# A change to a kernel

A Trainium2 kernel in raw Bass. Each change is traced through the code before it is run; then its result is given, and at the end why.

## The inputs

From the reference program:

~~~python
kernel_name = 'mk_adaln_ffn_d4_seqx_r8_e23ee9'
~~~

The reference program's inputs, by name, type and shape:

~~~text
x: float32 [128, 32, 512]
cond_128: float32 [128, 128]
fside_S_0: float32 [32]
L0_cond_weight: float32 [32, 8, 9]
L0_cond_c_weight: float32 [32, 128]
L0_ffn_inter_w: float32 [512, 2048]
L0_ffn_inter_b: float32 [2048]
L0_ffn_output_w: float32 [2048, 512]
L0_ffn_output_b: float32 [512]
L1_cond_W0: float32 [128, 128]
L1_cond_b0: float32 [128]
L1_cond_W1: float32 [128, 128]
L1_cond_b1: float32 [128]
L1_cond_W2: float32 [128, 8]
L1_cond_b2: float32 [8]
L1_cond_weight: float32 [8, 32, 32, 1]
L1_cond_bias_k: float32 [8, 32]
L1_ffn_w_gate: float32 [8, 170, 64]
L1_ffn_w_up: float32 [8, 170, 64]
L1_ffn_w_down: float32 [8, 64, 170]
L2_cond_W0: float32 [128, 128]
L2_cond_b0: float32 [128]
L2_cond_W1: float32 [128, 128]
L2_cond_b1: float32 [128]
L2_cond_W2: float32 [128, 8]
L2_cond_b2: float32 [8]
L2_cond_weight: float32 [8, 32, 32, 1]
L2_cond_bias_k: float32 [8, 32]
L2_ffn_base_W: float32 [512, 512]
L2_ffn_base_b: float32 [512]
L2_ffn_router_W: float32 [15, 512]
L2_ffn_router_b: float32 [15]
L2_ffn_A: float32 [8, 16, 512]
L2_ffn_B: float32 [8, 512, 16]
L2_ffn_expert_map: int32 [15]
L3_cond_W0: float32 [128, 128]
L3_cond_b0: float32 [128]
L3_cond_W1: float32 [128, 128]
L3_cond_b1: float32 [128]
L3_cond_W2: float32 [128, 8]
L3_cond_b2: float32 [8]
L3_cond_weight: float32 [8, 32, 32, 1]
L3_cond_bias_k: float32 [8, 32]
L3_ffn_w_gate: float32 [256, 512]
L3_ffn_s_wgate: float32 [256]
L3_ffn_w_up: float32 [256, 512]
L3_ffn_s_wup: float32 [256]
L3_ffn_w_down: float32 [512, 256]
L3_ffn_s_wdown: float32 [512]
L3_ffn_inv_gate: float32 [512]
L3_ffn_inv_up: float32 [512]
L3_ffn_inv_inter: float32 [256]
~~~

## The kernel

This version passes the check below. Parts that the changes do not touch are left out, as marked.

~~~python
from contextlib import ExitStack
import numpy as np
import concourse.bass as bass
from concourse import mybir
P = 128
F32 = mybir.dt.float32
F16 = mybir.dt.float16
BF16 = mybir.dt.bfloat16
I32 = mybir.dt.int32
ACT = mybir.ActivationFunctionType
ALU = mybir.AluOpType
AX = mybir.AxisListType
B, C, D = 128, 32, 512
# ... lines 14 to 16 left out
GT = 4
GR = GT * P
GROUPS = TILES // GT
PAIRS = GROUPS // 2
KD = D // P
TAPS, CGRP = 9, 8
# ... lines 23 to 26 left out
HK = 8
OH = 170
OD = D // HK
# ... lines 30 to 34 left out
SM = NE * RK + NR
I3 = 256
QMAX = 127.0
WS = 256.0
MAGIC = 1.5 * 2.0 ** 23
TRIPLES = [(1, 2, 3), (1, 4, 5), (1, 7, 6), (2, 4, 6), (2, 5, 7), (3, 4, 7), (3, 6, 5)]
def octonion_table():
# ... lines 42 to 49 left out
    part = np.abs(s).argmax(2)
    sign = s.sum(2)
    return [[int(v) for v in r] for r in part], [[int(v) for v in r] for r in sign]
PART, SIGN = octonion_table()
# ... lines 54 to 57 left out
def allocate_held(nc, tail, front):
    h = Held()
    def sb(name, shape, dt, ctx=tail):
        return ctx.enter_context(nc.sbuf_tensor(name, shape, dt))
    h.base = [sb(f"base_{s}", [P, KD, D + SM], F16) for s in ("high", "low")]
    h.loraB = [sb(f"lora_b_{s}", [P, D], F16) for s in ("high", "low")]
# ... lines 64 to 66 left out
    h.gu = sb("gate_up", [P, KD, 2 * I3], BF16)
    h.dn = sb("down", [P, I3 // P, D], BF16)
# ... lines 69 to 75 left out
    h.conv = [sb(f"conv_{s}", [P, TAPS, P], F16, front) for s in ("high", "low")]
    h.w1 = [sb(f"w1_{s}", [P, KD, F0], F16, front) for s in ("high", "low")]
    h.w2 = [sb(f"w2_{s}", [P, F0C, D], F16, front) for s in ("high", "low")]
    h.b1 = sb("b1", [P, F0C], F32, front)
    h.b2 = sb("b2_rows", [P, D], F32, front)
    h.gate = sb("oct_gate", [P, KD, F1], F16, front)
    h.up = sb("oct_up", [P, KD, F1], F16, front)
    h.down = sb("oct_down", [P, F1C, D], F16, front)
    h.tern = sb("oct_scales", [P, 3], F32, front)
    h.mix = [nc.dram_tensor(f"mix_{s}", [3, B, C * C], F16).ap() for s in ("high", "low")]
    h.bias = nc.dram_tensor("cond_bias", [4, ROWS], F32).ap()
# ... lines 87 to 99 stand in the diff
            return ctx.enter_context(nc.sbuf_tensor(name, shape, dt))
        def sem(name):
            return ctx.enter_context(nc.semaphore(name))
        bank = [ctx.enter_context(nc.psum_tensor(f"prep_bank{n}", [P, 512], F32)) for n in range(BANKS)]
# ... lines 104 to 112 stand in the diff
        ones = sb("ones", [P, P], F32)
        sums = sb("abs_sums", [P, 6], F32)
        half = sb("halves", [P, 6], F32)
        emb = sb("emb", [P, P], F32)
        embT = sb("embT", [P, P], F32)
        mw0, mw1 = sb("mlp_w0", [P, 3, P], F32), sb("mlp_w1", [P, 3, P], F32)
        mb0, mb1 = sb("mlp_b0", [P, 3], F32), sb("mlp_b1", [P, 3], F32)
        mw2, mb2 = sb("mlp_w2", [P, 3, HK], F32), sb("mlp_b2", [P, 3, HK], F32)
        h1, h2 = sb("mlp_h1", [P, 3, P], F32), sb("mlp_h2", [P, 3, P], F32)
        att = sb("att", [P, 3, C], F32)
        attT = sb("attT", [P, P], F32)
        top = sb("att_top", [P, 3], F32)
        total = sb("att_total", [P, 3], F32)
        mixw = sb("mix_weights", [P, C * C], F32)
        mixbk = sb("mix_biases", [P, C], F32)
        mixed = [sb(f"mixed_{s}", [P, C * C], F16) for s in ("high", "low")]
        mixedb = sb("mixed_bias", [P, 3, C], F32)
        parts2 = [sb(f"mixed_bias2_{s}", [P, C], F16) for s in ("high", "low")]
        base_b = sb("base_b_rows", [P, D], F32)
        base_high = sb("base_b_high", [P, D], F16)
        cw, cwT = sb("cw", [C, P], F32), sb("cwT", [P, C], F32)
        fside = sb("fside_rows", [P, C], F32)
# ... lines 135 to 143 stand in the diff
        s_high = sem("s_high")
        s_att, s_exp = sem("s_att"), sem("s_exp")
# ... lines 146 to 157 stand in the diff
            n = ITEM[name]
            eng.wait_ge(s_slot[n % SLOTS], 16 * sum(LOADS.get(ITEMS[m], 1) for m in range(n % SLOTS, n + 1, SLOTS)))
        def slot(name):
            return stage[:, ITEM[name] % SLOTS, :]
        def fill_free(pe, name):
            m = FILL[name]
            if m >= BANKS:
                pe.wait_ge(s_free[m % BANKS], m // BANKS)
        def bank_of(name):
            return bank[FILL[name] % BANKS]
        def full(eng, name):
            eng.wait_ge(s_full, FILL[name] + 1)
        def free(ins, name):
            ins.then_inc(s_free[FILL[name] % BANKS], 1)
        def been_read(eng, name):
            m = FILL[name]
            eng.wait_ge(s_free[m % BANKS], m // BANKS + 1)
        pieces = {i: [] for i in range(HK)}
# ... lines 176 to 180 left out
                    lo += k
        beside = [
            ("A", bank_of("A")[:, :].rearrange("p (c e) -> p c e", c=KD), [t[:, :, D:D + P] for t in h.base]),
            ("router", bank_of("router")[:, 0:KD * NR].rearrange("p (c e) -> p c e", c=KD),
# ... lines 185 to 192 stand in the diff
            (h.b2[:, :], a["L0_ffn_output_b"].partition_broadcast(P)),
            (base_b[:, :], a["L2_ffn_base_b"].partition_broadcast(P)),
            (h.router_b[:, :], a["L2_ffn_router_b"].partition_broadcast(P)),
            (emap[:, :], a["L2_ffn_expert_map"].partition_broadcast(P)),
            (h.inv_gate[:, :], a["L3_ffn_inv_gate"].partition_broadcast(P)),
            (h.inv_up[:, :], a["L3_ffn_inv_up"].partition_broadcast(P)),
            (h.inv_inter[:, :], a["L3_ffn_inv_inter"].partition_broadcast(P)),
            (h.s_gu[:, 0:I3], a["L3_ffn_s_wgate"].partition_broadcast(P)),
            (h.s_gu[:, I3:2 * I3], a["L3_ffn_s_wup"].partition_broadcast(P)),
            (h.s_dn[:, :], a["L3_ffn_s_wdown"].partition_broadcast(P)),
# ... lines 203 to 228 stand in the diff
                elif name.startswith("w2_"):
                    src = a["L0_ffn_output_w"].rearrange("(c a p) d -> c p a d", c=KD, p=P)[c]
                    sp.dma_start(dst.rearrange("p (a d) -> p a d", d=D), src).then_inc(done, 16)
                elif name in ("gate", "up"):
                    src = a["L1_ffn_w_" + name].rearrange("j o d -> o j d")
                    for lo, hi, at in ((0, P, 0), (P, OH, 1024)):
                        for twin in range(2):
                            v = dst[0:hi - lo, at:at + 1024].rearrange("p (j w d) -> p j w d", j=HK, w=2)
                            sp.dma_start(v[:, :, twin, :], src[lo:hi]).then_inc(done, 16)
                elif name == "tdown":
                    v = dst[0:OD, 0:HK * OH].rearrange("p (j f) -> p j f", j=HK)
                    sp.dma_start(v, a["L1_ffn_w_down"].rearrange("j o f -> o j f")).then_inc(done, 16)
# ... lines 241 to 248 left out
                elif name == "dn_A_router":
                    sp.dma_start(dst[:, 0:1024].rearrange("p (c d) -> p c d", d=I3),
                                 a["L3_ffn_w_down"].rearrange("(c p) d -> p c d", p=P)).then_inc(done, 16)
                    sp.dma_start(dst[:, 1024:1536], a["L2_ffn_A"].rearrange("e r d -> (e r) d")).then_inc(done, 16)
                    sp.dma_start(dst[0:NR, 1536:2048], a["L2_ffn_router_W"]).then_inc(done, 16)
                else:
# ... lines 255 to 272 stand in the diff
                                            bias=mb0[:, l:l + 1])
            free(last, "h1")
            full(act, "h2")
            for l in range(3):
                last = nc.scalar.activation(h2[:, l, :], bank_of("h2")[:, l * P:(l + 1) * P], ACT.Gelu,
                                            bias=mb1[:, l:l + 1])
# ... lines 279 to 295 stand in the diff
            act.dma_start(h.bias[0].rearrange("(b o) -> b o", o=C), ctxb[:, :]).then_inc(s_biasout, 16)
            for l in range(3):
                act.dma_start(h.bias[l + 1].rearrange("(b o) -> b o", o=C), mixedb[:, l, :]).then_inc(s_biasout, 16)
# ... lines 299 to 328 stand in the diff
            for c in range(KD):
                full(act, f"gu{c}")
                free(nc.scalar.copy(h.gu[:, c, :], bank_of(f"gu{c}")[:, :]), f"gu{c}")
            for c in range(I3 // P):
                full(act, f"dn{c}")
                free(nc.scalar.copy(h.dn[:, c, :], bank_of(f"dn{c}")[:, :]), f"dn{c}")
            for name, v, outs in beside:
                full(act, name)
# ... lines 337 to 342 stand in the diff
            def link(ins):
                steps[0] += 1
                ins.then_inc(s_pool, 1)
                pool.wait_ge(s_pool, steps[0])
# ... lines 347 to 351 left out
            link(nc.gpsimd.affine_select(out=h.identf[:, :], in_=ones[:, :], compare_op=ALU.is_equal, fill=0.0,
                                         base=0, pattern=[[-1, P]], channel_multiplier=1))
            link(nc.gpsimd.tensor_copy(h.identb[:, :], h.identf[:, :]))
            v = tapmask[:, :].rearrange("p (q c) -> p q c", c=CGRP)
            link(nc.gpsimd.affine_select(out=v, in_=v, compare_op=ALU.is_ge, fill=0.0, base=0,
# ... lines 357 to 396 stand in the diff
                    tapin[:, k, :].rearrange("p (q c) -> p q c", c=CGRP),
                    v[:, k, :].unsqueeze(1).to_broadcast([P, P // CGRP, CGRP]),
                    tapmask[:, :].rearrange("p (q c) -> p q c", c=CGRP), ALU.mult)
            last.then_inc(s_tapin, 1)
            nc.vector.tensor_scalar(h.base_rows[0:1, :], base_b[0:1, :], WS, None, ALU.mult)
# ... lines 402 to 429 stand in the diff
            been_read(dve, "mixb1")
            link(nc.vector.tensor_copy(parts2[0][:, :], mixedb[:, 1, :]))
            nc.vector.tensor_tensor(parts2[1][:, :], mixedb[:, 1, :], parts2[0][:, :], ALU.subtract
                                    ).then_inc(s_parts2, 1)
            full(dve, "cwT")
# ... lines 435 to 551 stand in the diff
                        out = bank_of(f"T{m}{g}")
                        fill_free(pe, f"T{m}{g}")
                        for jj in range(min(3, HK - 3 * g)):
# ... lines 555 to 559 left out
                        last.then_inc(s_full, 1)
                else:
                    for n, (lo, hi) in enumerate(((0, P), (P, OH))):
                        fill_free(pe, f"T2{n}")
                        for j in range(HK):
# ... lines 565 to 570 stand in the diff
                for c in range(kinds):
                    fill_free(pe, f"{name}{c}")
                    for o in range(4):
                        last = nc.tensor.transpose(bank_of(f"{name}{c}")[:, o * P:(o + 1) * P],
                                                   v[:, o, c * P:(c + 1) * P], ident[:, :])
                    last.then_inc(s_full, 1)
            loaded(pe, "dn_A_router")
            w = slot("dn_A_router")
            for c in range(I3 // P):
# ... lines 580 to 583 left out
                last.then_inc(s_full, 1)
            fill_free(pe, "A")
            for c in range(KD):
                last = nc.tensor.transpose(bank_of("A")[:, c * P:(c + 1) * P], w[:, 1024 + c * P:1024 + (c + 1) * P],
                                           ident[:, :])
            last.then_inc(s_full, 1)
            fill_free(pe, "router")
            for c in range(KD):
                last = nc.tensor.transpose(bank_of("router")[:, c * NR:(c + 1) * NR],
                                           w[0:NR, 1536 + c * P:1536 + (c + 1) * P], ident[0:NR, 0:NR])
            last.then_inc(s_full, 1)
# ... lines 595 to 597 left out
                last = nc.tensor.transpose(bank_of("B")[:, c * P:(c + 1) * P], slot("B")[:, c * P:(c + 1) * P],
                                           ident[:, :])
            last.then_inc(s_full, 1)
# ... lines 601 to 605 left out
def front_layers(nc, a, h):
    with ExitStack() as ctx:
        def sb(name, shape, dt):
            return ctx.enter_context(nc.sbuf_tensor(name, shape, dt))
        def sem(name):
            return ctx.enter_context(nc.semaphore(name))
        def psum(name):
            return ctx.enter_context(nc.psum_tensor(name, [P, 512], F32))
# ... lines 614 to 617 left out
        xs = [sb(f"x_{s}", [P, GT, XW], F16) for s in ("high", "low")]
        mix = [sb(f"mix_block_{s}", [P, 2, GT, P], F16) for s in ("high", "low")]
        rowb = sb("row_bias", [P, 2, GR], F32)
        cT = [sb(f"condT_{s}", [P, 2, KD, GR], F16) for s in ("high", "low")]
# ... lines 622 to 624 left out
        hid = [sb(f"hidden_{s}", [P, 2, GR], F16) for s in ("high", "low")]
# ... lines 626 to 642 left out
        def over_groups(eng, body):
            for layer in range(2):
                base = layer * PAIRS
# ... lines 646 to 653 left out
        def _(sp):
            def rows(t, g):
                return t.rearrange("(g t p) d -> g p t d", t=GT, p=P)[g]
            def load(layer, q, p):
                n = 2 * q + p
                g = n - GROUPS * layer
                wait(sp, s_xout[p], 16 * q)
                src = a["x"].rearrange("b c d -> (b c) d") if layer == 0 else h.x
                sp.dma_start(x[:, p, :, :], rows(src, g)).then_inc(s_xin[p], 16)
                wait(sp, s_cread, 4 * (n - 1))
                sp.dma_start(rowb[:, p, :], h.bias[layer].rearrange("(g r) -> g r", r=GR)[g]
                             .partition_broadcast(P)).then_inc(s_aux[p], 16)
                if layer > 0:
                    for s in range(2):
                        v = h.mix[s][layer - 1].rearrange("(g t j) (i o) -> g j i t o", t=GT, j=JB, o=C)[g]
                        for j in range(JB):
                            sp.dma_start(mix[s][C * j:C * j + C, p, :, C * j:C * j + C], v[j]).then_inc(s_aux[p], 16)
            sp.wait_ge(s_zero, 1)
            load(0, 0, 0)
            load(0, 0, 1)
            def body(layer, q, p, nxt, after):
                n = 2 * q + p
                g = n - GROUPS * layer
                if layer == 0:
                    sp.wait_ge(s_plus, 4 * (g + 1))
                else:
                    sp.wait_ge(s_oread, 4 * (n + 1))
                sp.dma_start(rows(h.x, g), x[:, p, :, :]).then_inc(s_xout[p], 16)
# ... lines 682 to 687 left out
        def _(act):
# ... lines 689 to 716 left out
        def _(pool):
# ... lines 718 to 733 left out
            def body(layer, q, p, nxt, after):
# ... lines 735 to 737 left out
                high, lows = (s_hh0, s_hl0) if layer == 0 else (s_hh1, s_hl1)
# ... lines 739 to 889 left out
def tail_layers(nc, a, h, out):
    with ExitStack() as ctx:
        def sb(name, shape, dt):
            return ctx.enter_context(nc.sbuf_tensor(name, shape, dt))
        def sem(name):
            return ctx.enter_context(nc.semaphore(name))
        def psum(name):
            return ctx.enter_context(nc.psum_tensor(name, [P, 512], F32))
# ... lines 898 to 905 left out
        xs = [sb(f"t_x_{s}", [P, GT, D], F16) for s in ("high", "low")]
        y = sb("t_y", [P, 2, GT, D], F32)
        ys = [sb(f"t_y_{s}", [P, GT, D], F16) for s in ("high", "low")]
        mix2 = [sb(f"mix2_{s}", [P, 2, GT, P], F16) for s in ("high", "low")]
        mix3 = [sb(f"mix3_{s}", [P, 2, GT, P], F16) for s in ("high", "low")]
# ... lines 911 to 913 left out
        cT = [sb(f"t_condT_{s}", [P, 2, KD, GR], F16) for s in ("high", "low")]
# ... lines 915 to 923 left out
        loraT = [sb(f"loraT_{s}", [P, GR], F16) for s in ("high", "low")]
# ... lines 925 to 951 left out
        s_xg, s_am, s_sc, s_rec, s_v, s_q = (
            sem("t_xg"), sem("t_am"), sem("t_sc"), sem("t_rec"), sem("t_v"), sem("t_q"))
# ... lines 954 to 1134 left out
        def _(dve):
# ... lines 1136 to 1139 left out
            def route(k, first):
                steps = [ROUTE_LINKS * k + (0 if first else 2)]
                def link(ins):
                    steps[0] = steps[0] + 1
                    ins.then_inc(s_link, 1)
                    dve.wait_ge(s_link, steps[0])
                if first:
                    for u in range(2):
                        dve.wait_ge(s_route, 2 * k + u + 1)
                        last = nc.vector.scalar_tensor_tensor(
# ... lines 1150 to 1186 left out
            def turned(w, tile):
                dve.wait_ge(s_qTmm, w + 1)
                nc.vector.tensor_scalar(qT[:, tile % 2, :, :], qT_view, -QMAX, QMAX, ALU.max, ALU.min).then_inc(s_qT, 1)
# ... lines 1190 to 1193 left out
            def gate_up(w, tile):
                s = tile % 2
                dve.wait_ge(s_gu, w + 1)
                for m, v in enumerate((gt, ut)):
                    last = nc.vector.scalar_tensor_tensor(out=v[:, s, :], in0=gu_bank[:, m * I3:(m + 1) * I3],
# ... lines 1199 to 1305 left out
            def turn(w, tile):
                pe.wait_ge(s_q, w + 1)
                for m in range(2 * KD):
                    kc = m % KD
                    ins = nc.tensor.transpose(qT_view[:, m, :], q[:, tile % 2, m // KD, kc * P:(kc + 1) * P],
                                              h.identb[:, :])
                ins.then_inc(s_qTmm, 1)
# ... lines 1313 to 1429 left out
~~~

## The check

Each version is built for the chip and then run in the instruction-level simulator with its race detector on. The run must end, and the outputs must be finite and agree with the reference within bounds. A version can fail by a data race, a semaphore race, a deadlock, NaN or inf, wrong values, a read of memory that it has not written, or a refusal by the build. The simulator fills memory that was never written with NaN and refuses most reads of bytes that still belong to an earlier tile.

## Change 1, to the kernel above

~~~diff
--- before.py
+++ after.py
@@ -87,13 +87,15 @@
     h.bias2 = nc.dram_tensor("cond_bias2_parts", [2, ROWS], F16).ap()
     h.x = nc.dram_tensor("x_between", [ROWS, D], F32).ap()
     return h
-FILLS = (["condT", "h1", "h2", "logits", "attT"] + [f"mix{l}{a}" for l in range(3) for a in range(2)]
-         + ["mixb0", "mixb1", "mixb2", "cwT", "ctx", "conv0", "conv1", "conv2",
-            "mean0", "T00", "T01", "T02", "mean1", "T10", "T11", "T12", "mean2", "T20", "T21"]
+FILLS = (["condT", "h1", "h2", "mean0", "logits", "T00", "T01", "T02", "attT", "mean1", "mix00", "mix01",
+          "T10", "T11", "T12", "mix10", "mix11", "mean2", "mix20", "mix21", "T20", "T21",
+          "mixb0", "mixb1", "mixb2", "cwT", "ctx", "conv0", "conv1", "conv2"]
          + [f"base{c}" for c in range(KD)] + [f"gu{c}" for c in range(KD)]
          + ["dn0", "dn1", "A", "router", "B"])
 FILL = {name: n for n, name in enumerate(FILLS)}
 BANKS = 8
+HIGHS = (["w1_0", "conv0", "conv1", "conv2"] + [f"w1_{c}" for c in range(1, KD)] + [f"w2_{c}" for c in range(KD)]
+         + [f"base{c}" for c in range(KD)] + ["A", "router", "B"])
 def prepare(nc, a, h):
     with ExitStack() as ctx:
         def sb(name, shape, dt):
@@ -104,9 +106,10 @@
         SLOTS = 3
         stage = sb("stage", [P, SLOTS, 2048], F32)
         above = sb("above", [P, 1024], F32)
-        T = sb("ternT", [P, HK, OH], F16)
         Td = [sb("ternT_down", [P, D], F16), sb("ternT_down_rest", [P, D], F16)]
         U = [sb("down_rows", [P, HK, D], F16), sb("down_rows_rest", [P, HK, D], F16)]
+        T = [sb("ternT", [P, HK, OH], F16)[:, :, :],
+             U[0][:, :, :].rearrange("p i d -> p (i d)")[:, 0:HK * OH].rearrange("p (j o) -> p j o", j=HK)]
         tapw = sb("tapw", [P, CGRP * TAPS], F32)
         tapmask = sb("tapmask", [P, P], F32)
         tapin = sb("tapin", [P, TAPS, P], F32)
@@ -135,9 +138,10 @@
         ctxb = sb("ctxb", [P, C], F32)
         emap = sb("expert_map_rows", [P, NR], I32)
         emapf = sb("expert_map_f", [P, NR], F32)
+        s_mlp = sem("s_mlp")
         s_small = sem("s_small")
         s_slot = [sem(f"s_slot{n}") for n in range(SLOTS)]
-        s_low = sem("s_low")
+        s_low = [sem("s_low_dve"), sem("s_low_pool")]
         s_const = sem("s_const")
         s_full = sem("s_full")
         s_free = [sem(f"s_free{n}") for n in range(BANKS)]
@@ -146,12 +150,13 @@
         s_mixh, s_mixout = sem("s_mixh"), sem("s_mixout")
         s_biasout, s_tapin = sem("s_biasout"), sem("s_tapin")
         s_sum, s_q = sem("s_sum"), sem("s_q")
-        s_placed = sem("s_placed")
         s_U, s_down = sem("s_U"), sem("s_down")
         s_parts2 = sem("s_parts2")
         s_dve, s_pool = sem("s_dve"), sem("s_pool")
-        ITEMS = ([f"w1_{c}" for c in range(KD)] + [f"w2_{c}" for c in range(KD)]
-                 + ["gate", "up", "tdown", "base", "gu", "dn_A_router", "B"])
+        WEIGHTS = [f"w{m}_{c}" for m in (1, 2) for c in range(KD)]
+        BY_POOL = (1, 4, 7)
+        BY_DVE = [n for n in range(2 * KD) if n not in BY_POOL]
+        ITEMS = ["gate", "up", "tdown"] + WEIGHTS + ["base", "gu", "dn_A_router", "B"]
         ITEM = {name: n for n, name in enumerate(ITEMS)}
         LOADS = {"gate": 4, "up": 4, "gu": 2, "dn_A_router": 3, "B": KD}
         def loaded(eng, name):
@@ -185,8 +190,13 @@
              [t[:, :, D + P:D + SM] for t in h.base]),
             ("B", bank_of("B")[:, :], [t[:, :] for t in h.loraB]),
         ]
-        small = [
-            (emb[:, :], a["cond_128"]),
+        def weight_parts(name):
+            n, c = WEIGHTS.index(name), int(name[-1])
+            if n < KD:
+                return slot(name), [t[:, c, :] for t in h.w1]
+            return slot(name).rearrange("p (a d) -> p a d", d=D), [t[:, 4 * c:4 * c + 4, :] for t in h.w2]
+        TERN = ("gate", "up", "tdown")
+        mlp, small = [(emb[:, :], a["cond_128"])], [
             (cw[:, :], a["L0_cond_c_weight"]),
             (fside[:, :], a["fside_S_0"].partition_broadcast(P)),
             (h.b1[:, :], a["L0_ffn_inter_b"].rearrange("(c p) -> p c", p=P)),
@@ -203,26 +213,33 @@
         ]
         for l in range(3):
             n = f"L{l + 1}_cond_"
-            small += [
+            mlp += [
                 (mw0[:, l, :], a[n + "W0"]), (mw1[:, l, :], a[n + "W1"]), (mw2[:, l, :], a[n + "W2"]),
                 (mb0[:, l:l + 1], a[n + "b0"].rearrange("(p o) -> p o", o=1)),
                 (mb1[:, l:l + 1], a[n + "b1"].rearrange("(p o) -> p o", o=1)),
                 (mb2[:, l, :], a[n + "b2"].partition_broadcast(P)),
+            ]
+            small = [
                 (mixw[C * l:C * l + HK, :], a[n + "weight"].rearrange("k o i u -> k (o i u)")),
                 (mixbk[C * l:C * l + HK, :], a[n + "bias_k"]),
-            ]
+            ] + small
         for j in range(JB):
-            small.append((tapw[C * j:C * j + C, :], a["L0_cond_weight"].rearrange("o i k -> o (i k)")))
-        SMALL = 16 * len(small)
+            small.insert(0, (tapw[C * j:C * j + C, :], a["L0_cond_weight"].rearrange("o i k -> o (i k)")))
+        MLP, SMALL = 16 * len(mlp), 16 * len(small)
         block = ctx.enter_context(nc.Block())
         @block.sync
         def _(sp):
             for n, name in enumerate(ITEMS):
                 if n >= SLOTS:
-                    if n - SLOTS < 2 * KD:
-                        sp.wait_ge(s_low, n - SLOTS + 1)
+                    last = ITEMS[n - SLOTS]
+                    if last in WEIGHTS:
+                        m = WEIGHTS.index(last)
+                        if m in BY_POOL:
+                            sp.wait_ge(s_low[1], BY_POOL.index(m) + 1)
+                        else:
+                            sp.wait_ge(s_low[0], BY_DVE.index(m) + 1)
                     else:
-                        been_read(sp, {"gate": "T02", "up": "T12", "tdown": "T21", "base": "base3"}[ITEMS[n - SLOTS]])
+                        been_read(sp, {"gate": "T02", "up": "T12", "tdown": "T21", "base": "base3"}[last])
                 done, dst, c = s_slot[n % SLOTS], slot(name), int(name[-1]) if name[-1].isdigit() else 0
                 if name.startswith("w1_"):
                     sp.dma_start(dst, a["L0_ffn_inter_w"][c * P:(c + 1) * P, :]).then_inc(done, 16)
@@ -255,18 +272,31 @@
                     for c in range(KD):
                         v = dst[:, c * P:(c + 1) * P].rearrange("p (e r) -> p e r", e=NE)
                         sp.dma_start(v, a["L2_ffn_B"].rearrange("e o r -> o e r")[c * P:(c + 1) * P]).then_inc(done, 16)
-            sp.wait_ge(s_U, 2)
-            for i in range(HK):
-                for part, r, k in pieces[i]:
-                    f = i * OH + r
-                    sp.dma_start(h.down[f % P:f % P + k, f // P, :],
-                                 U[part][r - part * P:r - part * P + k, i, :]).then_inc(s_down, 16)
-            sp.wait_ge(s_down, 16 * sum(len(p) for p in pieces.values()))
         @block.scalar
         def _(act):
+            for dst, src in mlp:
+                act.dma_start(dst, src, allow_slow_non_contiguous=True).then_inc(s_mlp, 16)
             for dst, src in small:
                 act.dma_start(dst, src, allow_slow_non_contiguous=True).then_inc(s_small, 16)
-            act.wait_ge(s_small, SMALL)
+            def turned(m):
+                for g in range(3):
+                    n = min(3, HK - 3 * g)
+                    full(act, f"T{m}{g}")
+                    free(nc.scalar.mul(T[m][:, 3 * g:3 * g + n, :], bank_of(f"T{m}{g}")[:, 0:n * OH].rearrange(
+                        "p (j o) -> p j o", j=n), -1.0), f"T{m}{g}")
+            def mix_high(l):
+                if l:
+                    act.wait_ge(s_mixout, 32 * l)
+                for g in range(2):
+                    full(act, f"mix{l}{g}")
+                    nc.scalar.copy(mixed[0][:, 512 * g:512 * g + 512], bank_of(f"mix{l}{g}")[:, :]).then_inc(s_mixh, 1)
+                act.wait_ge(s_mixh, 2 * l + 2)
+                act.dma_start(h.mix[0][l], mixed[0][:, :]).then_inc(s_mixout, 16)
+            def mix_low(l):
+                been_read(act, f"mix{l}0")
+                been_read(act, f"mix{l}1")
+                act.dma_start(h.mix[1][l], mixed[1][:, :]).then_inc(s_mixout, 16)
+            act.wait_ge(s_mlp, MLP)
             full(act, "h1")
             for l in range(3):
                 last = nc.scalar.activation(h1[:, l, :], bank_of("h1")[:, l * P:(l + 1) * P], ACT.Gelu,
@@ -279,17 +309,27 @@
             free(last, "h2")
             act.wait_ge(s_att, 1)
             nc.scalar.activation(att[:, :, 0:HK], att[:, :, 0:HK], ACT.Exp).then_inc(s_exp, 1)
-            for l in range(3):
-                if l:
-                    act.wait_ge(s_mixout, 32 * l)
-                for g in range(2):
-                    full(act, f"mix{l}{g}")
-                    nc.scalar.copy(mixed[0][:, 512 * g:512 * g + 512], bank_of(f"mix{l}{g}")[:, :]).then_inc(s_mixh, 1)
-                act.wait_ge(s_mixh, 2 * l + 2)
-                act.dma_start(h.mix[0][l], mixed[0][:, :]).then_inc(s_mixout, 16)
-                been_read(act, f"mix{l}0")
-                been_read(act, f"mix{l}1")
-                act.dma_start(h.mix[1][l], mixed[1][:, :]).then_inc(s_mixout, 16)
+            turned(0)
+            mix_high(0)
+            turned(1)
+            mix_low(0)
+            mix_high(1)
+            mix_low(1)
+            mix_high(2)
+            full(act, "T20")
+            free(nc.scalar.mul(Td[0][:, :], bank_of("T20")[:, :], -1.0), "T20")
+            full(act, "T21")
+            free(nc.scalar.mul(Td[1][0:OH - P, :], bank_of("T21")[0:OH - P, :], -1.0), "T21")
+            mix_low(2)
+            for c in range(KD):
+                loaded(act, f"w1_{c}")
+                nc.scalar.activation(h.w1[0][:, c, :], slot(f"w1_{c}"), ACT.Copy, scale=WS).then_inc(s_high, 1)
+                if c < 1:
+                    for g in range(3):
+                        n = min(4, TAPS - 4 * g)
+                        full(act, f"conv{g}")
+                        nc.scalar.copy(h.conv[0][:, 4 * g:4 * g + n, :], bank_of(f"conv{g}")[:, 0:n * P].rearrange(
+                            "p (k o) -> p k o", k=n)).then_inc(s_high, 1)
             for l in range(3):
                 been_read(act, f"mixb{l}")
             been_read(act, "ctx")
@@ -299,30 +339,16 @@
             act.wait_ge(s_parts2, 1)
             for s in range(2):
                 act.dma_start(h.bias2[s].rearrange("(b o) -> b o", o=C), parts2[s][:, :]).then_inc(s_biasout, 16)
-            for g in range(3):
-                n = min(4, TAPS - 4 * g)
-                full(act, f"conv{g}")
-                nc.scalar.copy(h.conv[0][:, 4 * g:4 * g + n, :], bank_of(f"conv{g}")[:, 0:n * P].rearrange(
-                    "p (k o) -> p k o", k=n)).then_inc(s_high, 1)
-            for c in range(KD):
-                loaded(act, f"w1_{c}")
-                nc.scalar.activation(h.w1[0][:, c, :], slot(f"w1_{c}"), ACT.Copy, scale=WS).then_inc(s_high, 1)
+            act.wait_ge(s_U, 1)
+            for i in range(HK):
+                for part, r, k in pieces[i]:
+                    f = i * OH + r
+                    act.dma_start(h.down[f % P:f % P + k, f // P, :],
+                                  U[part][r - part * P:r - part * P + k, i, :]).then_inc(s_down, 16)
             for c in range(KD):
                 loaded(act, f"w2_{c}")
                 nc.scalar.activation(h.w2[0][:, 4 * c:4 * c + 4, :], slot(f"w2_{c}").rearrange("p (a d) -> p a d", d=D),
                                      ACT.Copy, scale=WS).then_inc(s_high, 1)
-            for m in range(2):
-                if m:
-                    act.wait_ge(s_placed, 2)
-                for g in range(3):
-                    n = min(3, HK - 3 * g)
-                    full(act, f"T{m}{g}")
-                    free(nc.scalar.mul(T[:, 3 * g:3 * g + n, :], bank_of(f"T{m}{g}")[:, 0:n * OH].rearrange(
-                        "p (j o) -> p j o", j=n), -1.0), f"T{m}{g}")
-            full(act, "T20")
-            free(nc.scalar.mul(Td[0][:, :], bank_of("T20")[:, :], -1.0), "T20")
-            full(act, "T21")
-            free(nc.scalar.mul(Td[1][0:OH - P, :], bank_of("T21")[0:OH - P, :], -1.0), "T21")
             for c in range(KD):
                 full(act, f"base{c}")
                 nc.scalar.mul(h.base[0][:, c, 0:D], bank_of(f"base{c}")[:, :], WS).then_inc(s_high, 1)
@@ -337,6 +363,7 @@
                 nc.scalar.mul(outs[0], v, WS).then_inc(s_high, 1)
             act.wait_ge(s_mixout, 32 * 3)
             act.wait_ge(s_biasout, 16 * 6)
+            act.wait_ge(s_down, 16 * sum(len(p) for p in pieces.values()))
         @block.gpsimd
         def _(pool):
             steps = [0]
@@ -357,40 +384,105 @@
                                          pattern=[[-CGRP, P // CGRP], [0, CGRP]], channel_multiplier=1))
             nc.gpsimd.affine_select(out=v, in_=v, compare_op=ALU.is_ge, fill=0.0, base=CGRP - 1,
                                     pattern=[[CGRP, P // CGRP], [0, CGRP]], channel_multiplier=-1).then_inc(s_const, 1)
-            for m, M in enumerate((h.gate, h.up)):
-                for g in range(3):
-                    been_read(pool, f"T{m}{g}")
-                for j in range(HK):
-                    for i in range(1, HK, 2):
-                        k = PART[j][i]
-                        last = nc.gpsimd.tensor_scalar(M[64:P, i // 2, k * OH:(k + 1) * OH], T[64:P, j, :],
-                                                       float(SIGN[j][i]), None, ALU.mult)
-                last.then_inc(s_placed, 1)
-            been_read(pool, "T21")
-            for j in range(HK):
-                for i in range(HK):
-                    k = PART[j][i]
-                    last = nc.gpsimd.tensor_scalar(U[1][0:OH - P, i, k * OD:(k + 1) * OD],
-                                                   Td[1][0:OH - P, j * OD:(j + 1) * OD], float(SIGN[j][i]), None, ALU.mult)
-            last.then_inc(s_U, 1)
+            for n in BY_POOL:
+                src, outs = weight_parts(WEIGHTS[n])
+                pool.wait_ge(s_high, HIGHS.index(WEIGHTS[n]) + 1)
+                link(nc.gpsimd.tensor_scalar(src, src, WS, None, ALU.mult))
+                nc.gpsimd.tensor_tensor(outs[1], src, outs[0], ALU.subtract).then_inc(s_low[1], 1)
         @block.vector
         def _(dve):
             steps = [0]
-            highs = [0]
             def link(ins):
                 steps[0] += 1
                 ins.then_inc(s_dve, 1)
                 dve.wait_ge(s_dve, steps[0])
-            def low(out, src, high, scale):
-                highs[0] += 1
-                dve.wait_ge(s_high, highs[0])
-                return nc.vector.scalar_tensor_tensor(out=out, in0=src, scalar=scale, in1=high,
-                                                      op0=ALU.mult, op1=ALU.subtract)
+            def low(name, out, src, high, scale):
+                dve.wait_ge(s_high, HIGHS.index(name) + 1)
+                return nc.vector.scalar_tensor_tensor(out=out, in0=src, scalar=scale, in1=high, op0=ALU.mult,
+                                                      op1=ALU.subtract)
+            def low_weight(n):
+                src, outs = weight_parts(WEIGHTS[n])
+                low(WEIGHTS[n], outs[1], src, outs[0], WS).then_inc(s_low[0], 1)
+            def parts_of(m):
+                w = slot(TERN[m])
+                if m < 2:
+                    return [w[:, 0:1024], w[0:OH - P, 1024:2048]]
+                return [w[0:OD, 0:680], w[0:OD, 680:1360]]
+            def abs_sums(m):
+                loaded(dve, TERN[m])
+                if m < 2:
+                    for n, v in enumerate(parts_of(m)):
+                        v = v.rearrange("p (j w d) -> p j w d", j=HK, w=2)[:, :, 0, :]
+                        last = nc.vector.tensor_reduce(sums[0:(P, OH - P)[n], 2 * m + n:2 * m + n + 1], v, AX.XY,
+                                                       ALU.add, apply_absolute_value=True)
+                else:
+                    last = nc.vector.tensor_reduce(sums[0:OD, 4:5], slot("tdown")[0:OD, 0:1360], AX.X, ALU.add,
+                                                   apply_absolute_value=True)
+                last.then_inc(s_sum, 1)
+            def ternary(m):
+                full(dve, f"mean{m}")
+                link(nc.vector.tensor_reduce(half[:, 2 * m:2 * m + 1], bank_of(f"mean{m}")[:, 0:2], AX.X, ALU.add))
+                link(nc.vector.tensor_scalar(h.tern[:, m:m + 1], half[:, 2 * m:2 * m + 1], 1.0 / (HK * OH * OD), None,
+                                             ALU.mult))
+                link(nc.vector.tensor_scalar(half[:, 2 * m:2 * m + 1], h.tern[:, m:m + 1], 0.5, None, ALU.mult))
+                free(nc.vector.tensor_scalar(half[:, 2 * m + 1:2 * m + 2], h.tern[:, m:m + 1], -0.5, None, ALU.mult),
+                     f"mean{m}")
+                been_read(dve, f"mean{m}")
+                for last_part, v in enumerate(parts_of(m)):
+                    n, k = v.shape
+                    link(nc.vector.tensor_scalar(above[0:n, 0:k], v, half[0:n, 2 * m:2 * m + 1], None, ALU.is_gt))
+                    ins = nc.vector.scalar_tensor_tensor(out=v, in0=v, scalar=half[0:n, 2 * m + 1:2 * m + 2],
+                                                         in1=above[0:n, 0:k], op0=ALU.is_lt, op1=ALU.subtract)
+                    if last_part:
+                        ins.then_inc(s_q, 1)
+                    else:
+                        link(ins)
+            def mix_low(l):
+                if l:
+                    dve.wait_ge(s_mixout, 32 * l)
+                for g in range(2):
+                    dve.wait_ge(s_mixh, 2 * l + g + 1)
+                    free(nc.vector.tensor_tensor(mixed[1][:, 512 * g:512 * g + 512], bank_of(f"mix{l}{g}")[:, :],
+                                                 mixed[0][:, 512 * g:512 * g + 512], ALU.subtract), f"mix{l}{g}")
+            def place(m):
+                for g in range(3):
+                    been_read(dve, f"T{m}{g}")
+                for j in range(HK):
+                    for i in range(HK):
+                        k, lo = PART[j][i], 64 * (i % 2)
+                        last = nc.vector.tensor_scalar((h.gate, h.up)[m][lo:lo + 64, i // 2, k * OH:(k + 1) * OH],
+                                                       T[m][lo:lo + 64, j, :], float(SIGN[j][i]), None, ALU.mult)
+                return last
+            dve.wait_ge(s_mlp, MLP)
+            dve.wait_ge(s_const, 1)
+            full(dve, "condT")
+            free(nc.vector.tensor_copy(embT[:, :], bank_of("condT")[:, 0:P]), "condT")
+            abs_sums(0)
+            ternary(0)
+            full(dve, "logits")
+            link(nc.vector.tensor_tensor(att[:, :, 0:HK], bank_of("logits")[:, 0:3 * HK].rearrange(
+                "p (l k) -> p l k", l=3), mb2[:, :, :], ALU.add))
+            link(nc.vector.tensor_reduce(top[:, :], att[:, :, 0:HK], AX.X, ALU.max))
+            nc.vector.tensor_tensor(att[:, :, 0:HK], att[:, :, 0:HK], top[:, :].unsqueeze(2).to_broadcast([P, 3, HK]),
+                                    ALU.subtract).then_inc(s_att, 1)
+            abs_sums(1)
+            dve.wait_ge(s_exp, 1)
+            link(nc.vector.tensor_reduce(total[:, :], att[:, :, 0:HK], AX.X, ALU.add))
+            link(nc.vector.reciprocal(top[:, :], total[:, :]))
+            free(nc.vector.tensor_tensor(att[:, :, 0:HK], att[:, :, 0:HK],
+                                         top[:, :].unsqueeze(2).to_broadcast([P, 3, HK]), ALU.mult), "logits")
+            full(dve, "attT")
+            free(nc.vector.tensor_copy(attT[0:3 * C, :], bank_of("attT")[0:3 * C, 0:P]), "attT")
+            ternary(1)
+            abs_sums(2)
+            mix_low(0)
+            mix_low(1)
+            ternary(2)
+            mix_low(2)
             dve.wait_ge(s_small, SMALL)
             link(nc.vector.tensor_copy(emapf[:, :], emap[:, :]))
             for e in range(NE):
                 nc.vector.tensor_scalar(h.onehot[:, e, :], emapf[:, :], float(e), None, ALU.is_equal)
-            dve.wait_ge(s_const, 1)
             v = tapw[:, :].rearrange("p (c k) -> p k c", k=TAPS)
             for k in range(TAPS):
                 last = nc.vector.tensor_tensor(
@@ -402,28 +494,7 @@
             link(nc.vector.tensor_scalar(base_high[32:33, :], base_b[32:33, :], WS, None, ALU.mult))
             nc.vector.scalar_tensor_tensor(out=h.base_rows[32:33, :], in0=base_b[32:33, :], scalar=WS,
                                            in1=base_high[32:33, :], op0=ALU.mult, op1=ALU.subtract)
-            full(dve, "condT")
-            free(nc.vector.tensor_copy(embT[:, :], bank_of("condT")[:, 0:P]), "condT")
-            full(dve, "logits")
-            link(nc.vector.tensor_tensor(att[:, :, 0:HK], bank_of("logits")[:, 0:3 * HK].rearrange(
-                "p (l k) -> p l k", l=3), mb2[:, :, :], ALU.add))
-            link(nc.vector.tensor_reduce(top[:, :], att[:, :, 0:HK], AX.X, ALU.max))
-            nc.vector.tensor_tensor(att[:, :, 0:HK], att[:, :, 0:HK], top[:, :].unsqueeze(2).to_broadcast([P, 3, HK]),
-                                    ALU.subtract).then_inc(s_att, 1)
-            dve.wait_ge(s_exp, 1)
-            link(nc.vector.tensor_reduce(total[:, :], att[:, :, 0:HK], AX.X, ALU.add))
-            link(nc.vector.reciprocal(top[:, :], total[:, :]))
-            free(nc.vector.tensor_tensor(att[:, :, 0:HK], att[:, :, 0:HK],
-                                         top[:, :].unsqueeze(2).to_broadcast([P, 3, HK]), ALU.mult), "logits")
-            full(dve, "attT")
-            free(nc.vector.tensor_copy(attT[0:3 * C, :], bank_of("attT")[0:3 * C, 0:P]), "attT")
-            for l in range(3):
-                if l:
-                    dve.wait_ge(s_mixout, 32 * l)
-                for g in range(2):
-                    dve.wait_ge(s_mixh, 2 * l + g + 1)
-                    free(nc.vector.tensor_tensor(mixed[1][:, 512 * g:512 * g + 512], bank_of(f"mix{l}{g}")[:, :],
-                                                 mixed[0][:, 512 * g:512 * g + 512], ALU.subtract), f"mix{l}{g}")
+            low_weight(0)
             for l in range(3):
                 full(dve, f"mixb{l}")
                 free(nc.vector.tensor_copy(mixedb[:, l, :], bank_of(f"mixb{l}")[:, 0:C]), f"mixb{l}")
@@ -435,117 +506,43 @@
             free(nc.vector.tensor_copy(cwT[:, :], bank_of("cwT")[:, 0:C]), "cwT")
             full(dve, "ctx")
             free(nc.vector.tensor_tensor(ctxb[:, :], bank_of("ctx")[:, 0:C], fside[:, :], ALU.add), "ctx")
+            link(place(1))
+            been_read(dve, "T20")
+            been_read(dve, "T21")
+            for part, n in ((0, P), (1, OH - P)):
+                for j in range(HK):
+                    for i in range(HK):
+                        k = PART[j][i]
+                        last = nc.vector.tensor_scalar(U[part][0:n, i, k * OD:(k + 1) * OD],
+                                                       Td[part][0:n, j * OD:(j + 1) * OD], float(SIGN[j][i]), None,
+                                                       ALU.mult)
+            last.then_inc(s_U, 1)
+            low_weight(2)
             for g in range(3):
                 n = min(4, TAPS - 4 * g)
                 v = bank_of(f"conv{g}")[:, 0:n * P].rearrange("p (k o) -> p k o", k=n)
-                free(low(h.conv[1][:, 4 * g:4 * g + n, :], v, h.conv[0][:, 4 * g:4 * g + n, :], 1.0), f"conv{g}")
+                free(low(f"conv{g}", h.conv[1][:, 4 * g:4 * g + n, :], v,
+                         h.conv[0][:, 4 * g:4 * g + n, :], 1.0), f"conv{g}")
+            low_weight(3)
+            place(0)
+            low_weight(5)
+            low_weight(6)
             for c in range(KD):
-                low(h.w1[1][:, c, :], slot(f"w1_{c}"), h.w1[0][:, c, :], WS).then_inc(s_low, 1)
-            for c in range(KD):
-                low(h.w2[1][:, 4 * c:4 * c + 4, :], slot(f"w2_{c}").rearrange("p (a d) -> p a d", d=D),
-                    h.w2[0][:, 4 * c:4 * c + 4, :], WS).then_inc(s_low, 1)
-            for m, name in enumerate(("gate", "up", "tdown")):
-                loaded(dve, name)
-                w = slot(name)
-                if m < 2:
-                    parts = [w[:, 0:1024], w[0:OH - P, 1024:2048]]
-                    for n, v in enumerate(parts):
-                        v = v.rearrange("p (j w d) -> p j w d", j=HK, w=2)[:, :, 0, :]
-                        last = nc.vector.tensor_reduce(sums[0:(P, OH - P)[n], 2 * m + n:2 * m + n + 1], v, AX.XY,
-                                                       ALU.add, apply_absolute_value=True)
-                else:
-                    parts = [w[0:OD, 0:680], w[0:OD, 680:1360]]
-                    last = nc.vector.tensor_reduce(sums[0:OD, 4:5], w[0:OD, 0:1360], AX.X, ALU.add,
-                                                   apply_absolute_value=True)
-                last.then_inc(s_sum, 1)
-                full(dve, f"mean{m}")
-                link(nc.vector.tensor_reduce(half[:, 2 * m:2 * m + 1], bank_of(f"mean{m}")[:, 0:2], AX.X, ALU.add))
-                link(nc.vector.tensor_scalar(h.tern[:, m:m + 1], half[:, 2 * m:2 * m + 1], 1.0 / (HK * OH * OD), None,
-                                             ALU.mult))
-                link(nc.vector.tensor_scalar(half[:, 2 * m:2 * m + 1], h.tern[:, m:m + 1], 0.5, None, ALU.mult))
-                free(nc.vector.tensor_scalar(half[:, 2 * m + 1:2 * m + 2], h.tern[:, m:m + 1], -0.5, None, ALU.mult),
-                     f"mean{m}")
-                been_read(dve, f"mean{m}")
-                for last_part, v in enumerate(parts):
-                    n, k = v.shape
-                    link(nc.vector.tensor_scalar(above[0:n, 0:k], v, half[0:n, 2 * m:2 * m + 1], None, ALU.is_gt))
-                    ins = nc.vector.scalar_tensor_tensor(out=v, in0=v, scalar=half[0:n, 2 * m + 1:2 * m + 2],
-                                                         in1=above[0:n, 0:k], op0=ALU.is_lt, op1=ALU.subtract)
-                    if last_part:
-                        ins.then_inc(s_q, 1)
-                    else:
-                        link(ins)
-            for m, M in enumerate((h.gate, h.up)):
-                for g in range(3):
-                    been_read(dve, f"T{m}{g}")
-                for j in range(HK):
-                    for i in range(0, HK, 2):
-                        k = PART[j][i]
-                        last = nc.vector.tensor_scalar(M[0:64, i // 2, k * OH:(k + 1) * OH], T[0:64, j, :],
-                                                       float(SIGN[j][i]), None, ALU.mult)
-                last.then_inc(s_placed, 1)
-            been_read(dve, "T20")
-            for j in range(HK):
-                for i in range(HK):
-                    k = PART[j][i]
-                    last = nc.vector.tensor_scalar(U[0][:, i, k * OD:(k + 1) * OD], Td[0][:, j * OD:(j + 1) * OD],
-                                                   float(SIGN[j][i]), None, ALU.mult)
-            last.then_inc(s_U, 1)
-            for c in range(KD):
-                free(low(h.base[1][:, c, 0:D], bank_of(f"base{c}")[:, :], h.base[0][:, c, 0:D], WS), f"base{c}")
+                free(low(f"base{c}", h.base[1][:, c, 0:D], bank_of(f"base{c}")[:, :],
+                         h.base[0][:, c, 0:D], WS), f"base{c}")
             for name, v, outs in beside:
-                free(low(outs[1], v, outs[0], WS), name)
+                free(low(name, outs[1], v, outs[0], WS), name)
         @block.tensor
         def _(pe):
             ident = h.identf
             def matmul(out, lhsT, rhs):
                 return nc.tensor.matmul(out, lhsT, rhs, start=True, stop=True)
-            pe.wait_ge(s_small, SMALL)
-            pe.wait_ge(s_const, 1)
-            nc.tensor.transpose(bank_of("condT")[:, 0:P], emb[:, :], ident[:, :]).then_inc(s_full, 1)
-            been_read(pe, "condT")
-            for l in range(3):
-                last = matmul(bank_of("h1")[:, l * P:(l + 1) * P], mw0[:, l, :], embT[:, :])
-            last.then_inc(s_full, 1)
-            been_read(pe, "h1")
-            for l in range(3):
-                last = matmul(bank_of("h2")[:, l * P:(l + 1) * P], mw1[:, l, :], h1[:, l, :])
-            last.then_inc(s_full, 1)
-            been_read(pe, "h2")
-            for l in range(3):
-                last = matmul(bank_of("logits")[:, l * HK:(l + 1) * HK], h2[:, l, :], mw2[:, l, :])
-            last.then_inc(s_full, 1)
-            been_read(pe, "logits")
-            nc.tensor.transpose(bank_of("attT")[0:3 * C, 0:P], att[:, :, :].rearrange("p l k -> p (l k)"),
-                                ident[:, :]).then_inc(s_full, 1)
-            been_read(pe, "attT")
-            for l in range(3):
-                at = slice(C * l, C * l + HK)
-                w = mixw[at, :].rearrange("k (o i) -> k i o", i=C)
-                for g in range(2):
-                    fill_free(pe, f"mix{l}{g}")
-                    matmul(bank_of(f"mix{l}{g}")[:, :], attT[at, :], w[:, 16 * g:16 * g + 16, :]).then_inc(s_full, 1)
-            for l in range(3):
-                at = slice(C * l, C * l + HK)
-                fill_free(pe, f"mixb{l}")
-                matmul(bank_of(f"mixb{l}")[:, 0:C], attT[at, :], mixbk[at, :]).then_inc(s_full, 1)
-            fill_free(pe, "cwT")
-            nc.tensor.transpose(bank_of("cwT")[:, 0:C], cw[:, :], ident[0:C, 0:C]).then_inc(s_full, 1)
-            been_read(pe, "cwT")
-            fill_free(pe, "ctx")
-            matmul(bank_of("ctx")[:, 0:C], embT[:, :], cwT[:, :]).then_inc(s_full, 1)
-            pe.wait_ge(s_tapin, 1)
-            for g in range(3):
-                fill_free(pe, f"conv{g}")
-                for k in range(4 * g, min(4 * g + 4, TAPS)):
-                    last = nc.tensor.transpose(bank_of(f"conv{g}")[:, (k - 4 * g) * P:(k - 4 * g + 1) * P],
-                                               tapin[:, k, :], ident[:, :])
-                last.then_inc(s_full, 1)
-            for m, name in enumerate(("gate", "up", "tdown")):
-                w = slot(name)
+            def mean(m):
                 pe.wait_ge(s_sum, m + 1)
                 fill_free(pe, f"mean{m}")
                 matmul(bank_of(f"mean{m}")[:, 0:2], ones[:, :], sums[:, 2 * m:2 * m + 2]).then_inc(s_full, 1)
+            def turn(m):
+                w = slot(TERN[m])
                 pe.wait_ge(s_q, m + 1)
                 if m < 2:
                     for g in range(3):
@@ -565,6 +562,58 @@
                             last = nc.tensor.transpose(bank_of(f"T2{n}")[0:hi - lo, j * OD:(j + 1) * OD],
                                                        w[0:OD, j * OH + lo:j * OH + hi], ident[0:OD, 0:OD])
                         last.then_inc(s_full, 1)
+            def mix(l):
+                at = slice(C * l, C * l + HK)
+                w = mixw[at, :].rearrange("k (o i) -> k i o", i=C)
+                for g in range(2):
+                    fill_free(pe, f"mix{l}{g}")
+                    matmul(bank_of(f"mix{l}{g}")[:, :], attT[at, :], w[:, 16 * g:16 * g + 16, :]).then_inc(s_full, 1)
+            pe.wait_ge(s_mlp, MLP)
+            pe.wait_ge(s_const, 1)
+            nc.tensor.transpose(bank_of("condT")[:, 0:P], emb[:, :], ident[:, :]).then_inc(s_full, 1)
+            been_read(pe, "condT")
+            for l in range(3):
+                last = matmul(bank_of("h1")[:, l * P:(l + 1) * P], mw0[:, l, :], embT[:, :])
+            last.then_inc(s_full, 1)
+            been_read(pe, "h1")
+            for l in range(3):
+                last = matmul(bank_of("h2")[:, l * P:(l + 1) * P], mw1[:, l, :], h1[:, l, :])
+            last.then_inc(s_full, 1)
+            mean(0)
+            been_read(pe, "h2")
+            for l in range(3):
+                last = matmul(bank_of("logits")[:, l * HK:(l + 1) * HK], h2[:, l, :], mw2[:, l, :])
+            last.then_inc(s_full, 1)
+            turn(0)
+            been_read(pe, "logits")
+            fill_free(pe, "attT")
+            nc.tensor.transpose(bank_of("attT")[0:3 * C, 0:P], att[:, :, :].rearrange("p l k -> p (l k)"),
+                                ident[:, :]).then_inc(s_full, 1)
+            mean(1)
+            been_read(pe, "attT")
+            pe.wait_ge(s_small, SMALL)
+            mix(0)
+            turn(1)
+            mix(1)
+            mean(2)
+            mix(2)
+            turn(2)
+            for l in range(3):
+                at = slice(C * l, C * l + HK)
+                fill_free(pe, f"mixb{l}")
+                matmul(bank_of(f"mixb{l}")[:, 0:C], attT[at, :], mixbk[at, :]).then_inc(s_full, 1)
+            fill_free(pe, "cwT")
+            nc.tensor.transpose(bank_of("cwT")[:, 0:C], cw[:, :], ident[0:C, 0:C]).then_inc(s_full, 1)
+            been_read(pe, "cwT")
+            fill_free(pe, "ctx")
+            matmul(bank_of("ctx")[:, 0:C], embT[:, :], cwT[:, :]).then_inc(s_full, 1)
+            pe.wait_ge(s_tapin, 1)
+            for g in range(3):
+                fill_free(pe, f"conv{g}")
+                for k in range(4 * g, min(4 * g + 4, TAPS)):
+                    last = nc.tensor.transpose(bank_of(f"conv{g}")[:, (k - 4 * g) * P:(k - 4 * g + 1) * P],
+                                               tapin[:, k, :], ident[:, :])
+                last.then_inc(s_full, 1)
             for name, kinds in (("base", KD), ("gu", KD)):
                 loaded(pe, name)
                 v = slot(name).rearrange("p (c d) -> p c d", d=D)
~~~

### Trace

1. Hunks in order.
 - `FILLS` is reordered and `HIGHS` added. This touches PSUM bank numbers and the `s_full`, `s_free` and `s_high` values.
 - `T` becomes a pair; `T[1]` is a view of `U[0]`.
 - Semaphores: `s_mlp` is added, `s_low` becomes two, `s_placed` goes. `ITEMS` puts the ternary weights first.
 - `weight_parts` is added, and `small` splits into `mlp` and `small`.
 - SP: new slot waits; the `h.down` DMAs leave.
 - ACT: `turned`, `mix_high`, `mix_low`, new order, `h.down` DMAs.
 - Pool: three low halves replace the placement.
 - DVE: reordered, and takes all placement.
 - PE: `mean`, `turn` and `mix` interleaved.

2. PE order against `FILLS`. The numbers are condT 0, h1 1, h2 2, mean0 3, logits 4, T00-T02 5-7, attT 8, mean1 9, mix00/01 10-11, T10-T12 12-14, mix10/11 15-16, mean2 17, mix20/21 18-19, T20/T21 20-21, mixb 22-24, cwT 25, ctx 26, conv 27-29, base 30-33. PE issues condT, h1, h2, `mean(0)`, logits, `turn(0)`, attT, `mean(1)`, `mix(0)`, `turn(1)`, `mix(1)`, `mean(2)`, `mix(2)`, `turn(2)`, mixb, cwT, ctx, conv. The two agree, one `s_full` increment each. The Trainium skill's TensorE page says matmuls complete in program order, so `full` counts are sound.

3. Bank reuse. attT (bank 0) needs condT freed; mean1 needs h1; mix00 (bank 2) needs h2; mix01 needs mean0; T10 (bank 4) needs logits; T11 and T12 need T00 and T01; mix10 (bank 7) needs T02; mix11 needs attT; mean2 needs mean1; mix20/21 need mix00/01; T20/T21 need T10/T11. Later, mixb0 needs T12, cwT mean2, ctx mix20, and conv0-2 mix21, T20, T21. Each is freed exactly once. attT is the first fill numbered 8 or more, and `fill_free(pe, "attT")` is there. No bank holds two engines: DVE reads a mix bank only after `s_mixh`, when ACT's copy is done.

4. Can the interleaving deadlock early? PE `mean(0)` waits `s_sum` 1, which DVE gives after embT. DVE `ternary(0)` needs only mean0 and gives `s_q` 1. PE writes logits before `turn(0)`; DVE then gives `s_att`, ACT gives `s_exp`. `abs_sums(1)` between them needs only the "up" load. ACT `turned(0)` needs T00-T02, which PE issues before waiting on logits. After attT DVE runs `ternary(1)`, fed by `mean(1)`. No cycle.

5. Middle part. DVE runs `abs_sums(2)`, then `mix_low(0)`, fed by ACT `mix_high(0)`. DVE `mix_low(1)` waits `s_mixout` 32; ACT's low DMA 0 comes only after `turned(1)`, which needs PE `turn(1)` and `s_q` 2, already given. PE `mix(1)` needs T02 and attT freed, both earlier. PE `mix(2)` needs `mix_low(0)` only. DVE `ternary(2)` needs mean2, issued before `mix(2)`. ACT `mix_high(2)` waits 64, after its `mix_low(1)`. ACT then waits for T20, T21; PE `turn(2)` has `s_q` 3 by then. DVE `mix_low(2)` waits 64 and `s_mixh` 5, 6. It closes.

6. Can `s_mixout` be met by wrong increments? High DMA 1 is issued only after ACT waits 32, and high DMA 2 after 64, so 32 means both DMAs of layer 0. Reuse of `mixed[0]` also follows DVE's reads, through `been_read` in ACT's `mix_low(l)`.

7. Stage slots. Items: gate 0, up 1, tdown 2, w1_0..3 at 3-6, w2_0..3 at 7-10, base 11, gu 12, dn 13, B 14. SP waits at n=3,4,5: T02, T12, T21 read. PE's transposes of a slot end before those fills, and DVE's writes came before `s_q`. n=6 waits `s_low[0]`≥1 (w1_0); n=7 `s_low[1]`≥1; n=8 and 9 `s_low[0]`≥2 and 3; n=10 `s_low[1]`≥2; n=11 and 12 `s_low[0]`≥4 and 5; n=13 `s_low[1]`≥3; n=14 base3. `BY_DVE` is [0,2,3,5,6], exactly the order of `low_weight` calls. `loaded` for w1_0 is 64+16=80, built from the same `LOADS`.

8. `HIGHS`: w1_0, conv0-2, w1_1-3, w2_0-3, base0-3, A, router, B. ACT increments in that order: the `if c < 1` block puts conv after w1_0, and gu and dn do not touch `s_high`. All users look up by name.

9. Late deadlock? ACT copies w1_0 after its `mix_low(2)`, then waits for conv0. PE conv needs `s_tapin`, cwT and ctx. DVE gives `s_tapin`, needs `s_high` 1 for `low_weight(0)`, already given, then mixb, cwT, ctx. w1_3 needs `s_low[0]` 1, given. ACT waits `s_U` before w2; DVE's path to it is `place(1)`, T20/T21 and U, with no later ACT work. w2_1 needs `low_weight(2)`, just after `s_U`. w2_2 needs `low_weight(3)`, whose high is done. w2_3 needs Pool's w2_0. base and gu need `low_weight(5)` and (6). It closes.

10. Pool: `tensor_scalar(src, src, WS...)` overwrites the slot. Has ACT finished reading? The wait is `s_high >= HIGHS.index(...) + 1`, given by that copy, so yes. The next instruction reads after `link`. Multiplication by 256 is exact, so the low half is unchanged. Operands are SBUF only, legal for GpSimd.

11. `T[1]` over `U[0]`: 1360 of 4096 contiguous elements per partition. ACT writes it in `turned(1)`; `place(1)` waits T10-T12 freed, and `link(place(1))` waits for its last read before U is written. The VectorE queue is strict FIFO, so earlier reads are over too. `T[0]` has its own storage until `place(0)`. Placement offsets `lo = 64 * (i % 2)` equal the former two halves, input and output on the same partitions. U[1] uses 0:42, as before.

12. First reads of small data. ACT's biases, DVE's `mb2`, and PE's `emb`, `mw*` are all in `mlp`, and each engine waits `MLP`. `mixw`, `mixbk` and `cw` are read by PE after `SMALL`; `tapw`, `emap`, `base_b` and `fside` by DVE after `SMALL`. `s_const` now precedes DVE's first use of `sums` and `att`. The initialising lines are left out, but that wait comes no later relative to those uses than before.

13. Same-engine hazards. `sums` columns are disjoint per m, so `abs_sums(1)` cannot disturb `mean(0)`. `above` is rewritten only after later links. The `h.down` DMAs wait `s_U` 1, placed on the last of both U parts, and ACT waits the full `s_down` before the end. Growth in memory is nil and semaphores rise by one.

14. Weighing. No fault was found. The riskiest new access is the write of `U[0]` over `T[1]`, closed by `link(place(1))`; next is Pool's in-place scaling, closed by its `s_high` wait. The forecast is a pass, with residual risk in the left-out lines and the length of the wait chain.

Verdict before the run: it passes the check (chance of passing: 88 in 100).

### Result

The version passed the check.

## Why change 1 passed

A near version failed with a data race:

~~~text
RaceCondition: Single-core race (core 0)
WRITE(down_rows) without proper synchronization with prior op READ(down_rows) which is DVE instruction #79, but this WRITE is only synchronized with DVE instructions through #71.
Prior Instruction I-449 : DVE TensorScalarPtr out=[dt.float16@oct_up_set+5100:[[5440, 64], [1, 170]]] in=[dt.float16@down_rows_set:[[4096, 64], [1, 170]], 1] op0=AluOpType.mult reverse0=False op1=AluOpType.bypass reverse1=False apply_transpose=False is_tensor_scalar_addr=False is_scalar_tensor_tensor=False is_tensor_tensor_scan=False negate_second_output=False 
[cut]
~~~

From that version to this one:

~~~diff
--- before.py
+++ after.py
@@ -451,6 +451,7 @@
                     for i in range(HK):
                         k, lo = PART[j][i], 64 * (i % 2)
-                        nc.vector.tensor_scalar((h.gate, h.up)[m][lo:lo + 64, i // 2, k * OH:(k + 1) * OH],
-                                                T[m][lo:lo + 64, j, :], float(SIGN[j][i]), None, ALU.mult)
+                        last = nc.vector.tensor_scalar((h.gate, h.up)[m][lo:lo + 64, i // 2, k * OH:(k + 1) * OH],
+                                                       T[m][lo:lo + 64, j, :], float(SIGN[j][i]), None, ALU.mult)
+                return last
             dve.wait_ge(s_mlp, MLP)
             dve.wait_ge(s_const, 1)
@@ -506,5 +507,5 @@
             full(dve, "ctx")
             free(nc.vector.tensor_tensor(ctxb[:, :], bank_of("ctx")[:, 0:C], fside[:, :], ALU.add), "ctx")
-            place(1)
+            link(place(1))
             been_read(dve, "T20")
             been_read(dve, "T21")
~~~

The place most likely to break was the reuse of `U[0]`. `T[1]` is a view of its first 1360 elements per partition. `place(1)` reads that view on DVE, and the loop writing `U[part]` follows on the same engine. The waits `been_read(dve, "T20")` and `been_read(dve, "T21")` wait on ACT's copies out of PSUM. They say nothing about DVE's own reads of `T[1]`. What orders the reuse is `link(place(1))`: the last placement increments `s_dve`, and DVE waits for that value before it writes `U[0]`.

The near version called `place(1)` bare. Its message names a READ of `down_rows` by DVE instruction #79, writing `oct_up` at offset 5100. That is 3 x 1360 + 6 x 170, the placement with j = 0, i = 6. The later WRITE was covered only through #71. The writer is cut from the message; it is likely the first `U[0]` placement. The two hunks return `last` and link it. The deciding rule is the checker's, from the message: between two DVE instructions, program order does not cover a write after a read without a wait or an explicit drain. The near version was not run on a chip.

The other risks close too: fill order equals PE's issue order, `HIGHS` equals ACT's increment order, and `BY_DVE` equals the `low_weight` calls.

The trace in hindsight. Step 11 decided it, and step 14 named the same access and line. Recounted: T[1] covers 8 x 170 = 1360 of 8 x 512 = 4096; w1_0's load wait is 64 + 16 = 80; the `s_low[0]` waits run 1 to 5 and the `s_low[1]` waits 1 to 3; semaphores rise by one net. The result settles the doubt in step 14 about the long wait chain, in the simulator. Step 12 rested partly on left-out lines for what initialises `sums` and `att`.

To carry over. When a buffer is overlaid on another in raw Bass and one engine both reads the old view and writes the new one, look for a wait or an explicit drain on that engine that covers its own last read; waits on another engine's work that did not itself wait for that read do not cover it for the checker.
